# A change to a kernel

A Trainium2 kernel in raw Bass. Each change is traced through the code before it is run; then its result is given, and at the end why.

## The inputs

From the reference program:

~~~python
kernel_name = 'mk_xattn_seq_d2_seqx_r4_7c990b'
~~~

The reference program's inputs, by name, type and shape:

~~~text
x: float32 [8, 256, 512]
ctx_2048: float32 [8, 256, 512]
L0_xattn_theta_w: float32 [128, 256]
L0_xattn_theta_b: float32 [128]
L0_xattn_phi_w: float32 [128, 256]
L0_xattn_phi_b: float32 [128]
L0_xattn_g_w: float32 [128, 256]
L0_xattn_g_b: float32 [128]
L0_xattn_w_w: float32 [256, 128]
L0_xattn_w_b: float32 [256]
L0_xattn_bn_gamma: float32 [256]
L0_xattn_bn_beta: float32 [256]
L0_xattn_bn_mean: float32 [256]
L0_xattn_bn_var: float32 [256]
L1_xattn_ln1_scale: float32 [512]
L1_xattn_ln1_offset: float32 [512]
L1_xattn_wq1: float32 [512, 2048]
L1_xattn_bq1: float32 [2048]
L1_xattn_wk1: float32 [512, 2048]
L1_xattn_bk1: float32 [2048]
L1_xattn_wv1: float32 [512, 2048]
L1_xattn_bv1: float32 [2048]
L1_xattn_wo1: float32 [2048, 512]
L1_xattn_bo1: float32 [512]
L1_xattn_bias_k1: float32 [1, 1, 16, 128]
L1_xattn_bias_v1: float32 [1, 1, 16, 128]
L1_xattn_ln2_scale: float32 [512]
L1_xattn_ln2_offset: float32 [512]
L1_xattn_wq2: float32 [512, 2048]
L1_xattn_bq2: float32 [2048]
L1_xattn_wk2: float32 [512, 2048]
L1_xattn_bk2: float32 [2048]
L1_xattn_wv2: float32 [512, 2048]
L1_xattn_bv2: float32 [2048]
L1_xattn_wo2: float32 [2048, 512]
L1_xattn_bo2: float32 [512]
L1_xattn_bias_k2: float32 [1, 1, 16, 128]
L1_xattn_bias_v2: float32 [1, 1, 16, 128]
L1_xattn_ln_mlp_scale: float32 [512]
L1_xattn_ln_mlp_offset: float32 [512]
L1_xattn_w_fc1: float32 [512, 2048]
L1_xattn_b_fc1: float32 [2048]
L1_xattn_w_fc2: float32 [2048, 512]
L1_xattn_b_fc2: float32 [512]
~~~

## The kernel

This version passes the check below. Parts that the changes do not touch are left out, as marked.

~~~python
from contextlib import ExitStack
import numpy as np
import concourse.bass as bass
from concourse import mybir
F32 = mybir.dt.float32
F32R = mybir.dt.float32r
ALU = mybir.AluOpType
ACT = mybir.ActivationFunctionType
AX = mybir.AxisListType
B, TOK, D = 8, 256, 512
CI = 128
H, K, F = 16, 128, 2048
P = 128
EPS = 1e-5
HALVES = 2
CH = D // P
LAYERS = 2
BODIES = H // 2
MBODIES = F // 256
HBODIES = LAYERS * BODIES
NORMS = LAYERS + 1
SCALE = float(1.0 / np.sqrt(np.float32(K)))
CHUNKS = 4
TILES = B * TOK // P
GROUPS = HBODIES // 2
STEPS = HBODIES * CHUNKS
MSTEPS = MBODIES * CHUNKS
# ... lines 28 to 33 stand in the diff
        for i in range(16):
# ... lines 35 to 41 stand in the diff
        for t in range(TILES):
            out.append(("V", e, t))
            if e == 0 and t in L0_PARTS:
# ... lines 45 to 60 stand in the diff
    return None
def projection(s, h, half):
    return ("q", s, h, half) if s < STEPS else ("f", s - STEPS, h, half)
def slot_order(s, j):
    item = 4 * s + j
    if j in (0, 2):
        first, second = ([projection(s + 1, j // 2, half)] for half in range(2))
    elif j == 1:
# ... lines 69 to 93 stand in the diff
EVERYTHING = FRONT + [a for s, j in SLOTS for a in slot_order(s, j)] + last_order()
def numbered(kinds):
    names = {}
    for what, *a in EVERYTHING:
        if what in kinds:
            names.setdefault((what, *(a[:2] if what in "qf" else a)), len(names))
    return names
UNIT = numbered(("K", "V", "Z", "q", "f", "w", "W"))
KV = numbered(("K", "V"))
VS = numbered(("V",))
HI = numbered(("K", "V", "q"))
GELU = numbered(("f",))
L0 = numbered(("cT", "pg", "th", "M", "WM", "wy"))
TO_V, TO_A = ("cT", "pg"), ("th", "M", "WM", "wy")
def l0_taken(unit, by):
    return sum(u[0] in by for u in list(L0)[:L0[unit] + 1])
L0_LAST = list(L0)[-1]
def bass_xattn(nc, x_in, ctx_in, thw, thb, pgw, pgb, www, bncol, wa, wk, wv, wb, hcol, vrow,
               lncol, f1col, orow, out):
    ctx = ExitStack()
    with ctx:
        def sb(name, shape, dt=F32):
            return ctx.enter_context(nc.sbuf_tensor(name, [P, *shape], dt))
        def sem(name):
            return ctx.enter_context(nc.semaphore(name))
        def f(ap):
            return ap.bitcast(F32)
        def region(name, size):
            return sb(name, [size // 4]), nc.sbuf_base - size
        def at(first, size, *tensors):
            made, where = [], first
            for name, shape, dt in tensors:
                made.append(nc.alloc_sbuf_tensor_at(name, [P, *shape], dt, offset=where))
                where += 4 * int(np.prod(shape))
            assert where <= first + size
            return made
        x = sb("x", [TILES, D])
        assert (nc.sbuf_base - 4 * TILES * D) % 64 == 0
        _, r = region("turned_rows", 65536)
        cT, hT = at(r, 65536, ("cT", [2, CH, 2048], F32R)) + at(r, 65536, ("hT", [2, CH, 2048], F32R))
        raw = [sb(f"raw{i}", [CH, 256]) for i in range(2)]
        _, r = region("weights_a", 16384)
        (wks,) = at(r, 16384, ("wks", [2, CH, 512], F32R))
# ... lines 137 to 143 stand in the diff
        (oT,) = at(r + 8256, 8256, ("oT", [2, 2, 512], F32R))
        _, r = region("block_0", 16512)
        kb0, vb0 = at(r, 8256, ("kb0", [2, 2, 516], F32R)) + at(r + 8256, 8256, ("vb0", [2, 4, 256], F32R))
        xb, pg, th, wm, msb = at(r, 16512, ("xb", [2, D], F32), ("pg", [4, 256], F32), ("th", [D], F32),
                                 ("wm", [TOK], F32), ("msb", [P], F32))
        gT = at(r, 8256, ("gT0", [2, 2, 512], F32R)) + at(r + 8256, 8256, ("gT1", [2, 2, 512], F32R))
        _, r = region("queries", 8192)
        (qT,) = at(r, 8192, ("qT", [2, 2, 512], F32R))
        wth, wpg, www_s, pgb_s = at(r, 8192, ("wth", [2, CI], F32), ("wpg", [2, 2 * CI], F32), ("www_s", [TOK], F32),
# ... lines 153 to 161 stand in the diff
        hc = sb("hc", [4, 34])
        bkx = sb("bkx", [2, 34], F32R)
        lnc = sb("lnc", [2, 3 * CH])
        f1c = sb("f1c", [F // P])
        thb_s = sb("thb_s", [1])
        bnc = sb("bnc", [5, 2])
        bns = sb("bns", [2, 2])
        bnt = sb("bnt", [3, 2])
        minus_half = sb("minus_half", [4])
        stats = sb("stats", [4, 6])
        mv = sb("mv", [TILES, 2])
        vpe = sb("vpe", [TILES])
        rstd = sb("rstd", [TILES])
        nm = sb("nm", [2, 2])
        sums = sb("sums", [2, 2])
        rs = sb("rs", [2, 2])
        kbuf, vbuf = (kb0, kb1), (vb0, vb1)
        kd = nc.dram_tensor("kd", (HBODIES, CHUNKS, P, 2, 2, 516), F32, kind="Internal").ap()
        vd = nc.dram_tensor("vd", (GROUPS, CHUNKS, P, 2, 2, 4, 256), F32, kind="Internal").ap()
        U = ctx.enter_context(nc.psum_tensor("U", [P, RING, 512], F32))
        S = ctx.enter_context(nc.psum_tensor("S", [P, 2, 512], F32))
        T = ctx.enter_context(nc.psum_tensor("T", [P, 512], F32))
        O = ctx.enter_context(nc.psum_tensor("O", [P, 512], F32))
# ... lines 185 to 189 left out
        raw_in, split = ([sem(f"{s}{i}") for i in range(2)] for s in ("raw_in", "split"))
        vrow_in, vb_ready, hi_part = sem("vrow_in"), sem("vb_ready"), sem("hi_part")
        z_unit, z_free_v, z_free_a, z_hi, z_x = (sem("z_" + s) for s in ("unit", "free_v", "free_a", "hi", "x"))
        unit, free, hi, staged = sem("unit"), sem("free"), sem("hi"), sem("staged")
        sent = [sem(f"sent{i}") for i in range(4)]
        k_in, v_in = ([sem(f"{m}_in{i}") for i in range(2)] for m in "kv")
        ln_stats, ln_mv, ln_eps, ln_rstd, ln_z = (sem("ln_" + s) for s in ("stats", "mv", "eps", "rstd", "z"))
        ln_affine, ln_hi, ln_bias, brow_in = (sem(s) for s in ("ln_affine", "ln_hi", "ln_bias", "brow_in"))
        logit, turned, pv = sem("logit"), sem("turned"), sem("pv")
# ... lines 199 to 202 left out
        def bank(*name):
            return U[:, UNIT[name] % RING, :]
# ... lines 205 to 211 left out
            return stage[:, n % 4, :, :].rearrange("p q n -> p (q n)")[:, 0:1024].rearrange("p (g q n) -> p g q n", g=2, q=2)
        def value_slot(part, n):
            return value_slots(n)[:, :, part, :]
        def by_body(ap):
            return ap.rearrange("p (g n) -> p g n", g=2)
        def columns(c):
# ... lines 218 to 223 stand in the diff
        def _(sp):
            def load(i, n, src):
                if n:
                    sp.wait_ge(split[i], n)
                sp.dma_start(raw[i][:], src).then_inc(raw_in[i], 16)
            def load_o(E):
                load(1, use(E), wb[E].rearrange("p c (a n) -> p (c a) n", n=256))
            def load_v(e):
                for i in range(2):
                    load(i, 2 * e + 1, wv[2 * e + i])
                if e:
                    sp.wait_ge(vb_ready, e)
                sp.dma_start(raw_vb[:].rearrange("p a b n -> p (a b) n"),
# ... lines 237 to 245 left out
            def load_k(s):
                if s > 1:
                    sp.wait_ge(logit, 4 * (s - 2) + 4)
                sp.dma_start(f(kbuf[s % 2][:]), kd[s // CHUNKS, s % CHUNKS]).then_inc(k_in[s % 2], 16)
            def load_values(s):
                if s > 1:
                    sp.wait_ge(pv, 4 * (s - 2) + 4)
                sp.dma_start(f(vbuf[s % 2][:]), vd[s // CHUNKS // 2, s % CHUNKS, :, s // CHUNKS % 2]).then_inc(v_in[s % 2], 16)
            for c in range(CHUNKS):
                for t in range(4):
                    sp.dma_start(x[:, 4 * c + t, :], ctx_in[c, t]).then_inc(ctx_in_c[c], 16)
                if c == 0:
                    for i in range(2):
                        load(i, 0, wk[i])
            for src, dst in ((pgw, wpg), (thw, wth), (www, www_s)):
                sp.dma_start(dst[:], src).then_inc(l0_w, 16)
# ... lines 262 to 265 left out
            for what, *a in FRONT:
                if what == "K":
                    e, c, h = a
                    n = KV["K", e, c, h]
                    sp.wait_ge(free, UNIT["K", e, c, h] + 1)
                    sp.dma_start(kd[2 * e + h // 2, c, :, :, h % 2, :], f(stage[:, n % 4, :, :])).then_inc(sent[n % 4], 16)
                    if (c, h) == (2, 0):
                        if e + 1 < GROUPS:
                            for i in range(2):
                                load(i, 2 * e + 2, wk[2 * e + 2 + i])
                        else:
                            load(0, use(0), wa[0])
                            load_o(0)
                    if (c, h) == (3, 2) and 0 < e < GROUPS - 1:
                        load_x(e + 1)
                elif what == "V":
                    e, t = a
                    n = KV["V", e, t]
                    sp.wait_ge(staged, VS["V", e, t] + 1)
                    sp.dma_start(vd[e, t // 4, :, :, :, t % 4, :].rearrange("p g q n -> p (g q) n"),
                                 f(value_slots(n)).rearrange("p g q n -> p (g q) n")).then_inc(sent[n % 4], 16)
                    if t == 8 and e + 1 < GROUPS:
# ... lines 288 to 294 stand in the diff
                        load_k(0)
                        load_values(0)
            for i in range(4):
# ... lines 298 to 317 stand in the diff
                    sp.dma_start(out[c, t], x[:, 4 * c + t, :]).then_inc(stored, 16)
            sp.wait_ge(stored, 16 * TILES)
        @block.gpsimd
        def _(pool):
            pool.memset(ident[:], 0.0).then_inc(ident_zero, 1)
# ... lines 323 to 327 left out
            def halve(i, n, hi_part_of, lo_part_of, source):
                pool.wait_ge(raw_in[i], 16 * (n + 1))
                pool.tensor_copy(hi_part_of, source).then_inc(hi_part, 1)
                casts["done"] += 1
                pool.wait_ge(hi_part, casts["done"])
                pool.tensor_tensor(lo_part_of, source, f(hi_part_of), ALU.subtract).then_inc(split[i], 1)
            def keys(e):
                if e:
                    pool.wait_ge(unit, UNIT["K", e - 1, CHUNKS - 1, 3] + 1)
                for i in range(2):
                    to = slice(i * 256, i * 256 + 256)
                    halve(i, 2 * e, wks[:, 0, :, to], wks[:, 1, :, to], raw[i][:])
            def values(e):
                if e:
                    pool.wait_ge(free, UNIT["V", e - 1, TILES - 1] + 1)
                pool.wait_ge(vrow_in, 16 * (e + 1))
                pool.tensor_tensor(vb[:], raw_vb[:, :, 0, :], raw_vb[:, :, 1, :], ALU.subtract).then_inc(vb_ready, 1)
                for i in range(2):
                    to = slice(i * 256, i * 256 + 256)
                    halve(i, 2 * e + 1, wvs[:, 0, :, to], wvs[:, 1, :, to], raw[i][:])
# ... lines 348 to 370 stand in the diff
                for t in range(4 * c, 4 * c + 4):
                    pool.tensor_scalar(z[:, t % 4, :], x[:, t, :], mv[:, t, 0:1], rstd[:, t:t + 1],
                                       ALU.subtract, ALU.mult).then_inc(ln_z, 1)
            def add_bias(n, c):
                pool.wait_ge(brow_in, n * 16 + 16)
                pool.wait_ge(ln_z, n * TILES + 4 * c + 4)
                for t in range(4 * c, 4 * c + 4):
                    pool.tensor_tensor(x[:, t, :], x[:, t, :], brow[:], ALU.add).then_inc(ln_bias, 1)
            keys(0)
            pool.wait_ge(bn_step, 1)
            pool.tensor_tensor(bnt[:, 1, :], bnt[:, 0, :], minus_half[:, 0:2], ALU.pow).then_inc(bn_rstd, 1)
            for e in range(GROUPS):
                values(e)
                if e + 1 < GROUPS:
# ... lines 385 to 413 stand in the diff
        @block.tensor
        def _(pe):
            def product(o, lhs, rhs, start, stop):
                pe.matmul(o, lhs[0], rhs[0], start=start, stop=False)
                pe.matmul(o, lhs[0], rhs[1], start=False, stop=False)
                return pe.matmul(o, lhs[1], rhs[0], start=False, stop=stop)
            def parts(t, *ix):
                return t[(slice(None), 0, *ix)], t[(slice(None), 1, *ix)]
            def take(*name):
                if UNIT[name] >= RING:
                    pe.wait_ge(free, UNIT[name] - RING + 1)
                return bank(*name)
# ... lines 426 to 435 stand in the diff
                if t == 0:
                    for i in range(2):
                        pe.wait_ge(split[i], 2 * e + 2)
                o = take("V", e, t)
                for ch in range(CH):
                    mm = product(o, parts(cT, ch, slice(t * P, t * P + P)), parts(wvs, ch, slice(0, 512)), ch == 0, ch == CH - 1)
                mm.then_inc(unit, 1)
            def rows(n, c, ch):
                if ch == 0:
                    pe.wait_ge(ln_z, n * TILES + 4 * c + 4)
                o = take("Z", n, c, ch)
                for t in range(4):
                    mm = pe.transpose(o[:, t * P:t * P + P], z[:, t, ch * P:ch * P + P], ident[:])
# ... lines 449 to 470 stand in the diff
                    pe.wait_ge(free, UNIT["f", s, 1] + 1)
# ... lines 472 to 478 stand in the diff
                if b == 0:
                    pe.wait_ge(free, UNIT["q", s, h] + 1)
                if J % 4 == 0:
                    pe.wait_ge(k_in[s % 2], 16 * (s // 2 + 1))
                if J == 0:
                    pe.wait_ge(z_free_a, l0_taken(L0_LAST, TO_A))
                else:
                    pe.wait_ge(exped, J)
                for qt in range(2):
                    q0 = b * 256 + qt * P
                    mm = product(S[:, qt, 0:258], parts(qT, h, slice(q0, q0 + P)),
                                 parts(kbuf[s % 2], h, slice(b * 258, b * 258 + 258)), True, True)
                mm.then_inc(logit, 1)
            def turn(J):
# ... lines 493 to 495 left out
                for tt in range(2):
                    for qt in range(2):
                        at_ = (2 * tt + qt) * P
                        mm = pe.transpose(T[:, at_:at_ + P], probs[:, J % 2, qt, tt * P:tt * P + P], ident[:])
                mm.then_inc(turned, 1)
            def weighted(J):
# ... lines 502 to 507 left out
                for tt in range(2):
                    mm = product(O[:, 0:256], parts(vbuf[s % 2], 2 * b + tt, slice(h * P, h * P + P)),
                                 (PT[:, J % 2, 0, tt * 256:tt * 256 + 256], PT[:, J % 2, 1, tt * 256:tt * 256 + 256]),
                                 tt == 0, tt == 1)
                mm.then_inc(pv, 1)
            def first_attention(what, b, part):
                name = (what, b, part)
                if what == "cT":
# ... lines 516 to 521 left out
                elif what == "M":
                    pe.wait_ge(z_free_v, l0_taken(("pg", b, 1), TO_V))
                elif what == "WM":
                    pe.wait_ge(z_free_a, l0_taken(("M", b, 0), TO_A))
                elif what == "wy" and part == 0:
                    pe.wait_ge(z_free_a, l0_taken(("WM", b, 0), TO_A))
                if L0[name] >= 4:
                    former = list(L0)[L0[name] - 4]
                    if former[0] in TO_V:
                        pe.wait_ge(z_free_v, l0_taken(former, TO_V))
                    else:
                        pe.wait_ge(z_free_a, l0_taken(former, TO_A))
                o = l0_bank(*name)
                if what == "cT":
                    for t in range(4):
                        mm = pe.transpose(o[:, t * P:t * P + P], x[:, 4 * b + t, part * P:part * P + P], ident[:])
                elif what == "pg":
                    for i in range(2):
                        ch = 2 * part + i
                        for tt in range(2):
                            mm = pe.matmul(o[:, i * 256:i * 256 + 256], x[:, 2 * b + tt, ch * P:ch * P + P],
                                           wpg[:, tt, :], start=tt == 0, stop=tt == 1)
                elif what == "th":
                    for tt in range(2):
                        mm = pe.matmul(o, wth[:, tt, :], xb[:, tt, :], start=tt == 0, stop=tt == 1)
                elif what == "M":
                    for ch in range(CH):
                        mm = pe.matmul(o[:, 0:P], pg[:, ch, P:2 * P], pg[:, ch, 0:P], start=ch == 0, stop=ch == CH - 1)
                elif what == "WM":
                    mm = pe.matmul(o[:, 0:TOK], msb[:], www_s[:], start=True, stop=True)
                else:
                    mm = pe.matmul(o, wm[:, part * P:part * P + P], th[:], start=True, stop=True)
                mm.then_inc(z_unit, 1)
            pe.wait_ge(ident_ready, 1)
            for what, *a in EVERYTHING:
# ... lines 557 to 560 left out
                elif what == "Z":
                    rows(*a)
                elif what in ("q", "f"):
                    projected(what, *a)
                elif what in ("w", "W"):
                    output(what, *a)
                elif what == "L":
                    logits(*a)
                elif what == "T":
# ... lines 570 to 576 stand in the diff
            for dst, src in ((thb_s, thb), (bnc, bncol), (hc, hcol), (lnc, lncol), (f1c, f1col)):
                act.dma_start(dst[:], src).then_inc(consts_in, 16)
            act.wait_ge(consts_in, 16 * 5)
            act.activation(bkx[:, 0, :], hc[:, 2, :], ACT.Copy).then_inc(bk_hi, 1)
            act.wait_ge(negated, 2)
            def first_attention(what, b, part):
# ... lines 583 to 587 left out
                if what == "cT":
                    act.activation(cT[:, 0, part, columns(b)], o, ACT.Copy).then_inc(z_hi, 1)
                elif what == "th":
                    act.activation(th[:], o, ACT.Identity, bias=thb_s[:, 0:1]).then_inc(z_free_a, 1)
                elif what == "M":
                    act.activation(msb[:], o[:, 0:P], ACT.Copy, scale=1.0 / D).then_inc(z_free_a, 1)
# ... lines 594 to 606 left out
            def keys(e, c, h):
                n = KV["K", e, c, h]
                act.wait_ge(unit, UNIT["K", e, c, h] + 1)
# ... lines 610 to 613 left out
            def values(e, t):
                n = KV["V", e, t]
                act.wait_ge(free, UNIT["V", e, t] + 1)
                slot_free(n)
                act.activation(value_slot(0, n), by_body(tmp[:, t % 2, :]), ACT.Copy).then_inc(hi, 1)
            def rows(n, c, ch):
                k = (n * CHUNKS + c) * CH + ch
                act.wait_ge(unit, UNIT["Z", n, c, ch] + 1)
                if k > 1:
                    former = [u for u in UNIT if u[0] == "Z"][k - 2]
                    act.wait_ge(free, UNIT[former] + 1)
                else:
                    act.wait_ge(z_x, TILES)
                col = n * CH + ch
                act.activation(aff[:, k % 2, :], bank("Z", n, c, ch), ACT.Identity, bias=lnc[:, 1, col:col + 1],
                               scale=lnc[:, 0, col:col + 1]).then_inc(ln_affine, 1)
                act.wait_ge(ln_affine, k + 1)
                act.activation(hT[:, 0, ch, columns(c)], aff[:, k % 2, :], ACT.Copy).then_inc(ln_hi, 1)
            def queries(s, h):
                at_ = 2 * (s // CHUNKS) + h
                act.wait_ge(unit, UNIT["q", s, h] + 1)
                if s and h == 0:
                    act.wait_ge(logit, 4 * s - 1)
                elif s:
                    act.wait_ge(logit, 4 * s)
                act.activation(qT[:, 0, h, :], bank("q", s, h), ACT.Identity, bias=hc[:, 0, at_:at_ + 1]).then_inc(hi, 1)
            def hidden(m, i):
                at_ = 2 * (m // CHUNKS) + i
                act.wait_ge(unit, UNIT["f", m, i] + 1)
                if m:
                    act.wait_ge(free, UNIT["f", m - 1, i] + 1)
                act.activation(tmp[:, i, :], bank("f", m, i), ACT.Gelu, bias=f1c[:, at_:at_ + 1]).then_inc(gelu, 1)
                if m > 1 and i == 0:
                    act.wait_ge(unit, UNIT["W", m - 2, 3] + 1)
                elif m == 0 and i == 0:
                    act.wait_ge(logit, ITEMS - 4)
                elif m == 1 and i == 0:
                    act.wait_ge(pv, ITEMS - 4)
                act.wait_ge(gelu, GELU["f", m, i] + 1)
                act.activation(gT[m % 2][:, 0, i, :], tmp[:, i, :], ACT.Copy).then_inc(g_hi, 1)
# ... lines 654 to 666 left out
            def turned_hi(J):
                act.wait_ge(turned, J + 1)
                if J > 1:
                    act.wait_ge(pv, J - 1)
# ... lines 671 to 674 left out
            def weighted_hi(J):
                s, b, h = item(J)
                act.wait_ge(pv, J + 1)
# ... lines 678 to 683 left out
            for what, *a in FRONT:
                if what == "K":
                    keys(*a)
                elif what == "V":
                    values(*a)
                elif what == "Z":
                    rows(*a)
                elif what == "q":
                    if a[2] == 1:
# ... lines 693 to 698 stand in the diff
            for s, j in SLOTS:
                J = 4 * s + j
                if j % 2 and s + 1 < STEPS:
                    queries(s + 1, j // 2)
                elif j % 2:
                    hidden(0, j // 2)
# ... lines 705 to 719 stand in the diff
                elif what == "Z":
                    rows(*a)
                elif what == "f" and a[2] == 1:
                    hidden(*a[:2])
        @block.vector
        def _(dve):
            dve.wait_ge(consts_in, 16 * 5)
            dve.tensor_scalar(bnt[:, 0, :], bnc[:, 3, :], EPS, None, ALU.add).then_inc(bn_step, 1)
            dve.tensor_scalar(hc[:, 0, :], hc[:, 0, :], -SCALE, None, ALU.mult).then_inc(negated, 1)
            dve.tensor_scalar(lnc[:, :, 0:LAYERS * CH], lnc[:, :, 0:LAYERS * CH], -SCALE, None, ALU.mult).then_inc(negated, 1)
            dve.wait_ge(negated, 2)
            dve.wait_ge(bk_hi, 1)
            dve.tensor_tensor(bkx[:, 1, :], hc[:, 2, :], f(bkx[:, 0, :]), ALU.subtract).then_inc(bk_lo, 1)
            dve.wait_ge(bk_lo, 1)
            def batch_norm():
                dve.wait_ge(bn_rstd, 1)
                dve.tensor_tensor(bns[:, 0, :], bnc[:, 0, :], bnt[:, 1, :], ALU.mult).then_inc(bn_step, 1)
                dve.tensor_tensor(bnt[:, 2, :], bnc[:, 4, :], bnc[:, 2, :], ALU.subtract).then_inc(bn_step, 1)
                dve.wait_ge(bn_step, 3)
                dve.tensor_tensor(bnt[:, 2, :], bnt[:, 2, :], bns[:, 0, :], ALU.mult).then_inc(bn_step, 1)
                dve.wait_ge(bn_step, 4)
                dve.tensor_tensor(bns[:, 1, :], bnt[:, 2, :], bnc[:, 1, :], ALU.add).then_inc(bn_ready, 1)
            def tile_stats(t):
                dve.bn_stats(stats[:, t % 4, :], x[:, t, :]).then_inc(ln_stats, 1)
            def moments(n, c):
                for t in range(4 * c, 4 * c + 4):
                    dve.wait_ge(ln_stats, n * TILES + t + 1)
# ... lines 747 to 752 stand in the diff
                if what == "cT":
                    dve.wait_ge(z_hi, b * CH + part + 1)
                    dve.tensor_tensor(cT[:, 1, part, columns(b)], o, f(cT[:, 0, part, columns(b)]), ALU.subtract).then_inc(z_free_v, 1)
                elif what == "pg":
                    dve.wait_ge(z_unit, L0[name] + 1)
                    dve.tensor_tensor(pg[:, 2 * part:2 * part + 2, :], o.rearrange("p (a n) -> p a n", a=2),
                                      pgb_s[:].unsqueeze(1).to_broadcast([P, 2, 256]), ALU.add).then_inc(z_free_v, 1)
                elif what == "wy":
                    k = 2 * b + part
                    dve.wait_ge(z_free_a, l0_taken(name, TO_A))
# ... lines 763 to 767 left out
            def keys(e, c, h):
# ... lines 769 to 775 left out
                dve.scalar_tensor_tensor(out=key_slot(1, n), in0=by_batch(bank("K", e, c, h)), scalar=hc[:, 1, at_:at_ + 1],
                                         in1=f(key_slot(0, n)), op0=ALU.add, op1=ALU.subtract).then_inc(free, 1)
            def values(e, t):
# ... lines 779 to 781 left out
                dve.wait_ge(unit, UNIT["V", e, t] + 1)
                dve.tensor_tensor(tmp[:, t % 2, :], bank("V", e, t), vb[:].rearrange("p a n -> p (a n)"), ALU.add).then_inc(free, 1)
                dve.wait_ge(free, UNIT["V", e, t] + 1)
                dve.wait_ge(hi, HI["V", e, t] + 1)
                dve.tensor_tensor(value_slot(1, n), by_body(tmp[:, t % 2, :]), f(value_slot(0, n)), ALU.subtract).then_inc(staged, 1)
            def rows(n, c, ch):
                k = (n * CHUNKS + c) * CH + ch
                dve.wait_ge(ln_hi, k + 1)
                dve.tensor_tensor(hT[:, 1, ch, columns(c)], aff[:, k % 2, :], f(hT[:, 0, ch, columns(c)]), ALU.subtract).then_inc(free, 1)
            def queries(s, h):
                at_ = 2 * (s // CHUNKS) + h
                dve.wait_ge(hi, HI["q", s, h] + 1)
                dve.scalar_tensor_tensor(out=qT[:, 1, h, :], in0=bank("q", s, h), scalar=hc[:, 0, at_:at_ + 1],
                                         in1=f(qT[:, 0, h, :]), op0=ALU.add, op1=ALU.subtract).then_inc(free, 1)
            def hidden(m, i):
                dve.wait_ge(g_hi, GELU["f", m, i] + 1)
                dve.tensor_tensor(gT[m % 2][:, 1, i, :], tmp[:, i, :], f(gT[m % 2][:, 0, i, :]), ALU.subtract).then_inc(free, 1)
            def output(what, s, t):
                tile = 4 * (s % CHUNKS) + t
                if t == 0 and what == "w" and s % (BODIES * CHUNKS) < CHUNKS:
                    dve.wait_ge(ln_bias, s // (BODIES * CHUNKS) * TILES + 4 * (s % CHUNKS) + 4)
                if t == 0 and what == "W" and s < CHUNKS:
                    dve.wait_ge(ln_bias, LAYERS * TILES + 4 * s + 4)
                dve.wait_ge(unit, UNIT[what, s, t] + 1)
                dve.tensor_tensor(x[:, tile, :], x[:, tile, :], bank(what, s, t), ALU.add).then_inc(free, 1)
            def stats_of(s, t):
                dve.wait_ge(free, UNIT["w", s, t] + 1)
                tile_stats(4 * (s % CHUNKS) + t)
            def least_of(J):
                dve.wait_ge(logit, J + 1)
                dve.tensor_reduce(nm[:, J % 2, :], S[:, :, 0:257], AX.X, ALU.min).then_inc(least, 1)
# ... lines 813 to 815 left out
            def turned_lo(J):
                dve.wait_ge(pt_hi, J + 1)
                dve.tensor_tensor(PT[:, J % 2, 1, :], T[:], f(PT[:, J % 2, 0, :]), ALU.subtract).then_inc(pt, 1)
            def weighted_lo(J):
                s, b, h = item(J)
                to = slice(b * 256, b * 256 + 256)
                at_ = 2 * (s // CHUNKS) + h
                dve.wait_ge(o_hi, J + 1)
                dve.scalar_tensor_tensor(out=oT[:, 1, h, to], in0=O[:, 0:256], scalar=hc[:, 3, at_:at_ + 1],
                                         in1=f(oT[:, 0, h, to]), op0=ALU.add, op1=ALU.subtract).then_inc(o_done, 1)
            for k, (what, *a) in enumerate(FRONT):
                if k == CH:
# ... lines 828 to 831 left out
                    values(*a)
                elif what == "Z":
                    rows(*a)
                elif what == "q":
                    if a[2] == 1:
# ... lines 837 to 850 stand in the diff
                if J + 1 < ITEMS:
                    least_of(J + 1)
                if j % 2 and s + 1 < STEPS:
                    queries(s + 1, j // 2)
                elif j % 2:
                    hidden(0, j // 2)
                turned_lo(J)
                if j == 1 and s:
                    output("w", s - 1, 2)
                elif j == 3 and not z_of:
# ... lines 861 to 885 stand in the diff
                    output(what, *a)
                    if (what, *a) == ("w", STEPS - 1, 3):
                        for t in range(4):
                            stats_of(STEPS - 1, t)
                        moments(LAYERS, CHUNKS - 1)
def _laid_out(i):
    a = {k.replace("L0_xattn_", "").replace("L1_xattn_", "L1"): np.ascontiguousarray(v) for k, v in i.items()}
    def col(vec):
        return vec.reshape(-1, P).T
    def heads(*vecs):
        c = col(np.concatenate([v.reshape(-1) for v in vecs]))
        return np.concatenate([c, c[:, :2]], 1)
    def in_groups(w):
        return w.reshape(CH, P, -1, 256).transpose(2, 1, 0, 3)
    def out_groups(w):
        return w.reshape(-1, 2, P, D).transpose(0, 2, 1, 3)
# ... lines 902 to 905 left out
    vr = np.stack([np.concatenate([r.reshape(-1) for r in both(s)]).reshape(HBODIES, 256) for s in ("bv", "bias_v")], 1)
    tiles = (HALVES * 2, 4, P, D)
    lns = [[a[f"L1ln{n}_{s}"] for n in ("1", "2", "_mlp")] for s in ("scale", "offset")]
    return {
# ... lines 910 to 917 left out
        "wa": np.concatenate([q, q[:1]]),
# ... lines 919 to 927 left out
def kernel(**inputs):
# ... lines 929 to 933 left out
    out = nc.dram_tensor("out", (HALVES * 2, 4, P, D), F32, kind="ExternalOutput").ap()
    bass_xattn(nc, *args, out)
    r = run_bass_kernel_spmd(nc, [arrays], core_ids=[0])
    return r.results[0]["out"].reshape(B, TOK, D)
~~~

## The check

Each version is built for the chip and then run in the instruction-level simulator with its race detector on. The run must end, and the outputs must be finite and agree with the reference within bounds. A version can fail by a data race, a semaphore race, a deadlock, NaN or inf, wrong values, a read of memory that it has not written, or a refusal by the build. The simulator fills memory that was never written with NaN and refuses most reads of bytes that still belong to an earlier tile.

## Change 1, to the kernel above

~~~diff
--- before.py
+++ after.py
@@ -28,6 +28,9 @@
 ITEMS = 4 * STEPS
 RING = 4
 L0_PARTS = {1: ("pg", 0), 2: ("pg", 1), 3: ("th", 0), 5: ("M", 0), 7: ("WM", 0), 9: ("wy", 0), 10: ("wy", 1)}
+JOINT = {4: [("Z", 0, 0, 0)], 5: [("Z", 0, 0, 1)], 6: [("Z", 0, 0, 2)], 7: [("Z", 0, 0, 3)],
+         8: [("q", 0, 0, 0), ("q", 0, 0, 1)], 9: [("q", 0, 1, 0), ("q", 0, 1, 1)],
+         10: [("Z", 0, 1, 0)], 11: [("Z", 0, 1, 1)], 12: [("Z", 0, 1, 2), ("L", 0)], 13: [("Z", 0, 1, 3)], 14: [("X", 0)]}
 def front_order():
     out = [("cT", 0, ch) for ch in range(CH)]
     for e in range(GROUPS):
@@ -35,7 +38,7 @@
             c, h = divmod(i, 4)
             out.append(("K", e, c, h))
             if e == 0 and c + 1 < CHUNKS:
-                out.append(("cT", c + 1, h))
+                out += [("cT", c + 1, ch) for ch in ((0, 1), (2,), (3,), ())[h]]
             if e > 0 and i in L0_PARTS:
                 what, part = L0_PARTS[i]
                 out.append((what, e, part))
@@ -45,16 +48,10 @@
                 what, part = L0_PARTS[t]
                 out.append((what, e, part))
             if e == GROUPS - 1:
-                if t % 4 == 3:
-                    c = t // 4
-                    if c == 1:
-                        out += [("q", 0, h, s) for h in range(2) for s in range(2)]
-                    out += [("Z", 0, c, ch) for ch in range(CH)]
-                if t == 9:
-                    out.append(("L", 0))
+                out += JOINT.get(t, [])
     return out
 def norm_at(s):
-    for n in (1, 2):
+    for n in range(NORMS):
         c = s - 2 - (n * BODIES * CHUNKS - CHUNKS)
         if 0 <= c < CHUNKS:
             return n, c
@@ -69,25 +66,30 @@
         first, second = ([("w", s - 1, t)] if s else [] for t in (2, 3))
     else:
         first, second = ([("w", s, t)] for t in (0, 1))
+    rows = [("Z", *norm_at(s), ch) for ch in range(CH)] if norm_at(s) else None
     out = [("L", item + 1)] if item + 1 < ITEMS else []
     out += [("T", item)] + first
+    if rows and j in (1, 3):
+        out.append(rows[0 if j == 1 else 3])
     out += [("P", item - 1)] if item else []
     out += second
-    if norm_at(s) and j in (1, 2):
-        out += [("Z", *norm_at(s), ch) for ch in (2 * j - 2, 2 * j - 1)]
+    if rows and j in (1, 2):
+        out.append(rows[j])
     return out
 def last_order():
     def f(m, i):
         return [("f", m, i, half) for half in range(2)] if m < MSTEPS else []
     def rows(c):
         return [("Z", LAYERS, c, ch) for ch in range(CH)]
-    out = [("P", ITEMS - 1)] + f(1, 0) + [("w", STEPS - 1, 2), ("w", STEPS - 1, 3)] + f(1, 1) + rows(2)
-    for m in range(MSTEPS):
-        if m:
-            out += f(m + 1, 0) + f(m + 1, 1)
-        out += [("W", m, t) for t in range(4)]
-        if m == 1:
-            out += rows(3)
+    def mixed(m, c, before):
+        out = []
+        for t in range(4):
+            out += [rows(c)[ch] for ch in before[t]] + [("W", m, t)]
+        return out
+    out = [("P", ITEMS - 1)] + f(1, 0) + [("w", STEPS - 1, 2), ("w", STEPS - 1, 3)] + f(1, 1)
+    out += mixed(0, 2, ((0,), (1,), (2,), (3,))) + f(2, 0) + f(2, 1) + mixed(1, 3, ((), (0, 1), (2,), (3,)))
+    for m in range(2, MSTEPS):
+        out += f(m + 1, 0) + f(m + 1, 1) + [("W", m, t) for t in range(4)]
     return out
 FRONT = front_order()
 SLOTS = [(s, j) for s in range(STEPS) for j in range(4)]
@@ -137,7 +139,8 @@
         wqs, wos = at(r, 16384, ("wqs", [2, CH, 256], F32R), ("wos", [2, 2, D], F32R))
         _, r = region("weights_b", 16512)
         (wvs,) = at(r, 16512, ("wvs", [2, CH, 512], F32R))
-        kb1, vb1 = at(r, 16512, ("kb1", [2, 2, 516], F32R), ("vb1", [2, 4, 256], F32R))
+        kb1, vb1 = at(r, 8256, ("kb1", [2, 2, 516], F32R)) + at(r + 8256, 8256, ("vb1", [2, 4, 256], F32R))
+        wqs_c, wos_c = at(r, 8256, ("wqs_c", [2, CH, 256], F32R)) + at(r + 8256, 8256, ("wos_c", [2, 2, D], F32R))
         _, r = region("staged", 16512)
         (stage,) = at(r, 16512, ("stage", [4, 2, 516], F32R))
         (PT,) = at(r, 8256, ("PT", [2, 2, 512], F32R))
@@ -153,9 +156,9 @@
                                     ("pgb_s", [2 * CI], F32))
         z = sb("z", [4, D])
         aff = sb("aff", [2, 512])
-        tmp = sb("tmp", [2, 512])
-        vb = sb("vb", [2, 256])
-        raw_vb = sb("raw_vb", [2, 2, 256])
+        _, r = region("spare", 10240)
+        tmp, vb, raw_vb = at(r, 10240, ("tmp", [2, 512], F32), ("vb", [2, 256], F32), ("raw_vb", [2, 2, 256], F32))
+        (wqs_b,) = at(r, 10240, ("wqs_b", [2, CH, 256], F32R))
         probs = sb("probs", [2, 2, 258])
         brow = sb("brow", [D])
         ident = sb("ident", [P])
@@ -218,6 +221,10 @@
             return slice(c * 512, c * 512 + 512)
         def item(J):
             return J // 4, (J % 4) // 2, J % 2
+        def query_weights(E):
+            return wqs if E % 2 == 0 else wqs_b if E < HBODIES else wqs_c
+        def output_weights(E):
+            return wos_c if E > HBODIES and E % 2 else wos
         def use(E):
             return 2 * GROUPS + E
         @block.sync
@@ -288,7 +295,7 @@
                         load_v(e + 1)
                     if t == 12 and e == 0:
                         load_x(1)
-                    if t == 8 and e + 1 == GROUPS:
+                    if t == 2 and e + 1 == GROUPS:
                         sp.wait_ge(z_x, TILES)
                         for i in range(4):
                             sp.wait_ge(sent[i], 16 * 8)
@@ -298,20 +305,23 @@
                 sp.wait_ge(sent[i], 16 * len(KV) // 4)
             load_k(1)
             load_values(1)
+            load(0, use(1), wa[1])
             for E in range(HBODIES):
-                load(0, use(E + 1), wa[E + 1])
                 for c in range(CHUNKS):
                     s = E * CHUNKS + c + 1
                     if 1 < s < STEPS:
                         load_k(s)
                         load_values(s)
+                    if c == 2:
+                        load(0, use(E + 2), wa[E + 2])
                     if c == 1:
                         load_o(E + 1)
                         if E in (1, BODIES + 1):
                             bias_row(1 + E // BODIES)
             for E in range(HBODIES, HBODIES + MBODIES - 1):
-                load(0, use(E + 1), wa[E + 1])
                 load_o(E + 1)
+                if E + 2 < HBODIES + MBODIES:
+                    load(0, use(E + 2), wa[E + 2])
             for c in range(CHUNKS):
                 for t in range(4):
                     sp.wait_ge(free, UNIT["W", MSTEPS - CHUNKS + c, t] + 1)
@@ -348,23 +358,33 @@
             def queries(E):
                 if E == 0:
                     pool.wait_ge(unit, UNIT["K", GROUPS - 1, CHUNKS - 1, 3] + 1)
+                elif E == 1:
+                    pool.wait_ge(staged, len(VS))
                 elif E <= HBODIES:
-                    pool.wait_ge(unit, UNIT["q", E * CHUNKS - 1, 1] + 1)
+                    pool.wait_ge(unit, UNIT["q", (E - 1) * CHUNKS - 1, 1] + 1)
+                elif E == HBODIES + 1:
+                    pool.wait_ge(logit, ITEMS)
                 else:
-                    pool.wait_ge(unit, UNIT["f", (E - HBODIES) * CHUNKS - 1, 1] + 1)
-                halve(0, use(E), wqs[:, 0], wqs[:, 1], raw[0][:])
+                    pool.wait_ge(unit, UNIT["f", (E - 1 - HBODIES) * CHUNKS - 1, 1] + 1)
+                w = query_weights(E)
+                halve(0, use(E), w[:, 0], w[:, 1], raw[0][:])
             def outputs(E):
                 if E == 0:
                     pool.wait_ge(unit, UNIT["K", GROUPS - 1, CHUNKS - 1, 3] + 1)
                 elif E <= HBODIES:
                     pool.wait_ge(unit, UNIT["w", E * CHUNKS - 1, 3] + 1)
+                elif E == HBODIES + 1:
+                    pool.wait_ge(pv, ITEMS)
                 else:
-                    pool.wait_ge(unit, UNIT["W", (E - HBODIES) * CHUNKS - 1, 3] + 1)
-                halve(1, use(E), wos[:, 0], wos[:, 1], raw[1][:].rearrange("p (c a) n -> p c (a n)", c=2))
-            def normalise(n, c):
+                    pool.wait_ge(unit, UNIT["W", (E - 1 - HBODIES) * CHUNKS - 1, 3] + 1)
+                w = output_weights(E)
+                halve(1, use(E), w[:, 0], w[:, 1], raw[1][:].rearrange("p (c a) n -> p c (a n)", c=2))
+            def deviation(n, c):
                 own = slice(4 * c, 4 * c + 4)
                 pool.wait_ge(ln_eps, CHUNKS * n + c + 1)
                 pool.tensor_tensor(rstd[:, own], vpe[:, own], minus_half[:], ALU.pow).then_inc(ln_rstd, 1)
+            def normalise(n, c):
+                deviation(n, c)
                 if (n, c) != (0, 0):
                     pool.wait_ge(unit, UNIT["Z", n if c else n - 1, (c - 1) % CHUNKS, CH - 1] + 1)
                 pool.wait_ge(ln_rstd, CHUNKS * n + c + 1)
@@ -385,29 +405,32 @@
                     keys(e + 1)
             normalise(0, 0)
             queries(0)
+            outputs(0)
             normalise(0, 1)
-            outputs(0)
+            add_bias(0, 0)
             normalise(0, 2)
-            add_bias(0, 0)
+            queries(1)
             normalise(0, 3)
             for c in range(1, CHUNKS):
                 add_bias(0, c)
             for E in range(HBODIES):
                 last = E % BODIES == BODIES - 1
                 n = 1 + E // BODIES
+                if E:
+                    queries(E + 1)
                 if last:
                     normalise(n, 0)
-                queries(E + 1)
-                if last:
                     normalise(n, 1)
                     add_bias(n, 0)
                     normalise(n, 2)
                 outputs(E + 1)
                 if last:
-                    add_bias(n, 1)
-                    normalise(n, 3)
-                    add_bias(n, 2)
-                    add_bias(n, 3)
+                    if n < LAYERS:
+                        normalise(n, 3)
+                    else:
+                        deviation(n, 3)
+                    for c in range(1, CHUNKS):
+                        add_bias(n, c)
             for E in range(HBODIES, HBODIES + MBODIES - 1):
                 queries(E + 1)
                 outputs(E + 1)
@@ -426,10 +449,10 @@
             def keys(e, c, h):
                 if c == 0 and h % 2 == 0:
                     pe.wait_ge(split[h // 2], 2 * e + 1)
-                if e == 0 and h == 0:
-                    pe.wait_ge(z_free_v, l0_taken(("cT", c, CH - 1), TO_V))
                 o = take("K", e, c, h)
                 for ch in range(CH):
+                    if e == 0 and h == 0:
+                        pe.wait_ge(z_free_v, l0_taken(("cT", c, ch), TO_V))
                     mm = product(o, parts(wks, ch, slice(h * P, h * P + P)), parts(cT, ch, columns(c)), ch == 0, ch == CH - 1)
                 mm.then_inc(unit, 1)
             def values(e, t):
@@ -449,22 +472,23 @@
                 mm.then_inc(unit, 1)
             def projected(what, s, h, half):
                 c = s % CHUNKS
+                E = s // CHUNKS + (HBODIES if what == "f" else 0)
+                fresh = s % (BODIES * CHUNKS) < CHUNKS
                 if half == 0:
                     if c == 0 and h == 0:
-                        pe.wait_ge(split[0], use(s // CHUNKS + (HBODIES if what == "f" else 0)) + 1)
-                    if h == 0 and what == "q" and s % (BODIES * CHUNKS) < CHUNKS:
-                        pe.wait_ge(free, UNIT["Z", s // (BODIES * CHUNKS), c, CH - 1] + 1)
-                    if h == 0 and what == "f" and s < CHUNKS:
-                        pe.wait_ge(free, UNIT["Z", LAYERS, c, CH - 1] + 1)
+                        pe.wait_ge(split[0], use(E) + 1)
                     take(what, s, h)
+                if h == 0 and fresh:
+                    pe.wait_ge(free, UNIT["Z", E // BODIES, c, 2 * half + 1] + 1)
                 o = bank(what, s, h)
                 for ch in (2 * half, 2 * half + 1):
-                    mm = product(o, parts(wqs, ch, slice(h * P, h * P + P)), parts(hT, ch, columns(c)), ch == 0, ch == CH - 1)
+                    mm = product(o, parts(query_weights(E), ch, slice(h * P, h * P + P)), parts(hT, ch, columns(c)), ch == 0, ch == CH - 1)
                 if half == 1:
                     mm.then_inc(unit, 1)
             def output(what, s, t):
+                E = s // CHUNKS + (HBODIES if what == "W" else 0)
                 if s % CHUNKS == 0 and t == 0:
-                    pe.wait_ge(split[1], use(s // CHUNKS + (HBODIES if what == "W" else 0)) + 1)
+                    pe.wait_ge(split[1], use(E) + 1)
                 if what == "w" and t in (0, 2):
                     pe.wait_ge(o_done, 4 * s + t + 2)
                 if what == "W" and t == 0:
@@ -472,7 +496,7 @@
                 o = take(what, s, t)
                 src = oT if what == "w" else gT[s % 2]
                 for h in range(2):
-                    mm = product(o, parts(src, h, slice(t * P, t * P + P)), parts(wos, h, slice(0, D)), h == 0, h == 1)
+                    mm = product(o, parts(src, h, slice(t * P, t * P + P)), parts(output_weights(E), h, slice(0, D)), h == 0, h == 1)
                 mm.then_inc(unit, 1)
             def logits(J):
                 s, b, h = item(J)
@@ -570,7 +594,7 @@
                     turn(*a)
                 elif what == "P":
                     weighted(*a)
-                else:
+                elif what != "X":
                     first_attention(what, *a)
         @block.scalar
         def _(act):
@@ -693,6 +717,7 @@
                         queries(*a[:2])
                 elif what == "L":
                     exponentials(0)
+                elif what == "X":
                     divided(0)
                 else:
                     first_attention(what, *a)
@@ -705,15 +730,15 @@
                 turned_hi(J)
                 if J + 1 < ITEMS:
                     exponentials(J + 1)
-                z_of = norm_at(s) if j > 1 else None
-                if z_of:
-                    rows(*z_of, 2 * j - 4)
+                z_of = norm_at(s)
+                if z_of and j > 1:
+                    rows(*z_of, j - 1)
                 if J:
                     weighted_hi(J - 1)
                 if J + 1 < ITEMS:
                     divided(J + 1)
-                if z_of:
-                    rows(*z_of, 2 * j - 3)
+                if z_of and j in (1, 3):
+                    rows(*z_of, 0 if j == 1 else 3)
             for what, *a in last_order():
                 if what == "P":
                     weighted_hi(*a)
@@ -747,6 +772,12 @@
                     dve.bn_aggr(mv[:, t, :], stats[:, t % 4, :]).then_inc(ln_mv, 1)
                 dve.wait_ge(ln_mv, n * TILES + 4 * c + 4)
                 dve.tensor_scalar(vpe[:, 4 * c:4 * c + 4], mv[:, 4 * c:4 * c + 4, 1], EPS, None, ALU.add).then_inc(ln_eps, 1)
+            def normalise(n, c):
+                dve.wait_ge(ln_rstd, CHUNKS * n + c + 1)
+                dve.wait_ge(unit, UNIT["Z", n, c - 1, CH - 1] + 1)
+                for t in range(4 * c, 4 * c + 4):
+                    dve.tensor_scalar(z[:, t % 4, :], x[:, t, :], mv[:, t, 0:1], rstd[:, t:t + 1],
+                                      ALU.subtract, ALU.mult).then_inc(ln_z, 1)
             def first_attention(what, b, part):
                 name = (what, b, part)
                 o = l0_bank(*name)
@@ -837,14 +868,16 @@
                         queries(*a[:2])
                 elif what == "L":
                     least_of(0)
+                elif what == "X":
                     inverted(0)
                 else:
                     first_attention(what, *a)
             for s, j in SLOTS:
                 J = 4 * s + j
-                z_of = norm_at(s) if j > 1 else None
-                measured = norm_at(s + 1)
+                z_of, z_former, measured = norm_at(s), norm_at(s - 1), norm_at(s + 1) if s else None
                 if j == 0 and s:
+                    if z_former:
+                        rows(*z_former, 3)
                     output("w", s - 1, 1)
                 elif j == 2 and s:
                     output("w", s - 1, 3)
@@ -861,25 +894,28 @@
                     output("w", s, 0)
                 if J + 1 < ITEMS:
                     inverted(J + 1)
-                if z_of:
-                    rows(*z_of, 2 * j - 4)
+                if z_of and j > 1:
+                    rows(*z_of, j - 1)
                 if J:
                     weighted_lo(J - 1)
-                if z_of:
-                    rows(*z_of, 2 * j - 3)
-                    if j == 3:
-                        output("w", s, 0)
-                if measured:
-                    for t in ((0,), (1,), (2, 3), ())[j]:
+                if z_of and j == 1:
+                    rows(*z_of, 0)
+                if z_of and j == 3:
+                    output("w", s, 0)
+                if measured and s > 1:
+                    for t in ((0, 1), (2,), (3,), ())[j]:
                         stats_of(s - 1, t)
-                    if j == 3:
+                    if j == 2:
                         moments(*measured)
+            rows(*norm_at(STEPS - 1), 3)
             output("w", STEPS - 1, 1)
             for what, *a in last_order():
                 if what == "P":
                     weighted_lo(*a)
                 elif what == "Z":
                     rows(*a)
+                    if tuple(a) == (LAYERS, CHUNKS - 2, CH - 1):
+                        normalise(LAYERS, CHUNKS - 1)
                 elif what == "f" and a[2] == 1:
                     hidden(*a[:2])
                 elif what in ("w", "W"):
~~~

### Trace

1. Hunks in order.
 - `JOINT` places `Z`, `q`, `L`, `X` in the tail of FRONT. `cT` is emitted as (0,1),(2),(3),().
 - `norm_at` now covers n=0. `slot_order`/`last_order` spread `Z` among `w`/`W`.
 - SBUF: `kb1`/`vb1` split, `wqs_c`/`wos_c` over them, `wqs_b` over `tmp`,`vb`,`raw_vb`.
 - Helpers `query_weights`, `output_weights`.
 - SP: block loads at t==2, `wa[E+2]` at c==2.
 - Pool: new waits, `deviation`, new order.
 - PE: per-`ch` waits on `cT` and on Z.
 - ACT: `X`, row places.
 - DVE: `normalise`, row places, `moments` at j==2.

2. Coverage of norms. STEPS=64, BODIES=8. n=0 gives c=s+2, so s=0→(0,2), s=1→(0,3). n=1 gives s=30..33; n=2 gives s=62,63 (c=0,1). JOINT holds (0,0),(0,1); `last_order` holds (2,2),(2,3). Each Z appears once, in increasing k, so `[u for u in UNIT if u[0]=="Z"][k-2]` names the right former one. `norm_at(-1)` yields (0,1) as `z_former`, but it is used only under `j == 0 and s`. `measured` at s=0 is None. Closed.

3. Does DVE increment `free` in UNIT order? For a norm step the PE numbers: q(s+1,0), w(s-1,2), Z0, w(s-1,3), Z1, q(s+1,1), Z2, w(s,0), Z3, w(s,1). DVE: j=1 queries, w2, Z0; j=2 w3 at the start, then Z1; j=3 queries, Z2, w(s,0); next j=0 Z3, w1. Identical. At s=63 the tail is `rows(*norm_at(STEPS - 1), 3)`, w(63,1), then `last_order` item by item. Equal.

4. Does the four-bank ring lock in a slot? Step s=1: Z(0,3,1) needs q(2,0) freed, which DVE does early in slot (1,1); its inputs are already issued. Z2 in (1,2) needs Z0, done by ACT and DVE at the end of (1,1). Z3 in (1,3) needs Z1, done in (1,2). q(2,0,1) in slot (1,0) needs free Z(0,2,3), which DVE does at the start of (1,0) after ACT's end of (0,3). ACT's preceding `divided(4)` depends on L(4) and `inverted(4)`, both earlier. No cycle.

5. hT lies over cT. Z(0,0,*) follow V(7,4..7), and V(7,0..3), the readers of columns 0–511, precede them. ACT waits `unit` for Z, and the Trainium skill states matmuls complete in program order, so those reads have ended. Z(0,1,*) follow V(7,10..13); tiles 4–7 are past. Z(0,2) comes after all V. Safe. The q products wait on free Z 1 for ch 0,1 and Z 3 for ch 2,3.

6. The early load at t==2. `kb0`/`vb0` lie over `xb`,`pg`,`th`,`wm`,`msb`. `sp.wait_ge(z_x, TILES)` follows all `wy`; `sent[i] >= 128` covers the 32 stores K0 and V0, eight per slot. The wait needs nothing SP has yet to send for V(7,3..). It ends. L(0) at t==12 has its k_in, and q(0,0) comes at t==8.

7. `wqs_b`: 8192 bytes over 10240. Is anything still reading `tmp`? `queries(1)` waits `staged >= len(VS)`=128; DVE's subtract follows ACT's `hi`, so tmp, vb are idle; Pool's last read of raw_vb is covered too, since DVE had waited for its `vb_ready`. On the other end, ACT's `hidden(0,0)` writes tmp after unit f(0,0), which is later than q(63,1), the last reader of E=15. E=16 uses `wqs`. Both directions are ordered.

8. `wqs_c`/`wos_c`: 8192 each in 8256. E=17 waits `logit >= 256` and `pv >= 256`, after the last reads of kb1 and vb1 (s=63). E=18 goes to wqs after f(3,1) and to wos after W(3,3); E=19 to wqs_c after f(7,1). For E=2..16 the wait is q((E-1)*4-1,1), the last step of E-2. `outputs` for E≤16 keeps one buffer and waits w(4E-1,3). Right indices.

9. raw[0] loads: wa[0] in FRONT, wa[1] after it, 2..17 in the E loop, 18..23 after. `load` waits split≥use(E+2), meaning `queries(E+1)` ended. At E=8, c=2 SP waits queries(9), which is behind `add_bias(1,3)` and `normalise(1,3)`, needing Z(1,2,3) at slot (32,3). load_k(35) has already been issued, so PE arrives. At E=0 it waits queries(1), whose raw came before. No hang.

10. Pool order for layer 0: `normalise(0,2)` needs Z(0,1,3) (t=13); `queries(1)` needs the V tail; `normalise(0,3)` needs Z(0,2,3) in (0,3), before Z(0,3,0) in (1,1). DVE's w(1,0) needs add_bias(0,1), which follows and depends on nothing later. The load of brow for n=0 stands in a left-out line; every printed SP line after FRONT starts lacks it, so nothing shows it late.
 For n=1: outputs(8) waits w(31,3) in (32,1), before `normalise(1,3)`; its ln_eps 8 comes at s=32, j=2. Consistent.

11. Tail, n=2. `normalise(2,2)` needs ln_eps 11 (s=63, j=2) and Z(2,1,3). outputs(16) waits w(63,3); `deviation(2,3)` waits ln_eps 12 from DVE right after w(63,3). DVE `normalise(2,3)` waits ln_rstd 12 and unit Z(2,2,3). Then add_bias 1..3 proceed: W(1,0) waits ln_bias 40, reached without W. Can `ln_z`, now raised by Pool and DVE, be met by the wrong increments? DVE's four come only after Z(2,2,3), which PE issued after ln_z≥44, all of Pool's; so 44 and 48 are unambiguous. z is free because unit Z(2,2,3) covers all its readers. mv was awaited through ln_mv, x through `free` in `stats_of`.

12. `stats`: at j=0 tiles 0,1 after w(s-1,1) at the slot's start; j=1 tile 2 after w2; j=2 tile 3 after w3, then moments. Each waits its own `free`. Next chunk's bn_stats follow the ln_mv wait. Holds.

13. `cT`: K(c,0) waits per ch; cT(c+1,3) is emitted at K(c,2), before K(c+1,0), and the three engines follow FRONT. `X` increments nothing on PE; ACT and DVE both move divided/inverted, so order is kept. T(0) comes after X. The first gT uses (logit and pv at ITEMS-4) are unaffected by kb1's split. The operands of the new DVE op are SBUF fp32 with fp32 pointer scalars, allowed.

14. Weighing: no fault was followed to failure. The riskiest new access is Pool's write of wqs_b over tmp/vb, closed by `pool.wait_ge(staged, len(VS))`, with the return closed by ACT's wait on unit f(0,0). Second is the shared `ln_z`, closed by DVE's wait on unit Z(2,2,3). The forecast is a pass, with left-out lines as the residue.

Verdict before the run: it passes the check (chance of passing: 86 in 100).

### Result

The version passed the check. It also gave the right result on a Trainium2 chip.

## Why change 1 passed

A near version deadlocked:

~~~text
DeadlockException: Deadlock detected!
simulate(): machine quiescent with 50 timeline(s) still parked — deadlock:
  core 0 I-1046: parked on SemWait { wait: SyncWait { sync_type: semaphore, id: 118, ant_name: Some("split0"), wait_mode: sem_ge_imm, wait_value: Some(34), wait_reg: None }, receive_overhead_ns: 0 }
  core 0 I-14901: parked on SemWait { wait: SyncWait { sync_type: semaphore, id: 129, ant_name: Some("free"), wait_mode: sem_ge_imm, wait_value: Some(684), wait_reg: None }, receive_overhead_ns: 29 }
~~~

From that version to this one:

~~~diff
--- before.py
+++ after.py
@@ -915,4 +915,6 @@
                 elif what == "Z":
                     rows(*a)
+                    if tuple(a) == (LAYERS, CHUNKS - 2, CH - 1):
+                        normalise(LAYERS, CHUNKS - 1)
                 elif what == "f" and a[2] == 1:
                     hidden(*a[:2])
@@ -923,5 +925,4 @@
                             stats_of(STEPS - 1, t)
                         moments(LAYERS, CHUNKS - 1)
-                        normalise(LAYERS, CHUNKS - 1)
 def _laid_out(i):
     a = {k.replace("L0_xattn_", "").replace("L1_xattn_", "L1"): np.ascontiguousarray(v) for k, v in i.items()}
~~~

The easiest place to break is the last layer norm, where DVE itself computes chunk 3 in `normalise(LAYERS, CHUNKS - 1)`. That function waits for `UNIT["Z", n, c - 1, CH - 1]`, that is unit `Z(2,2,3)`. PE can issue it only while DVE keeps freeing ring banks.

The line that keeps it right is `if tuple(a) == (LAYERS, CHUNKS - 2, CH - 1):`. The call comes after DVE's `rows` for `Z(2,2,3)`, so that unit is already finished.

The near version made the call right after `moments(LAYERS, CHUNKS - 1)`. Counted from the code, the units before `last_order()` number 680, so `f(1,0)`, `w(63,2)`, `w(63,3)`, `f(1,1)` are 680 to 683 and `W(0,1)` is 687. DVE had freed 683 units and then parked, with `f(1,1)` still to free. `W(0,1)` needs 687 - 4 + 1 = 684, the value in the message, so I-14901 is likely that PE wait. `Z(2,2,3)` is unit 690, behind it.

The other line is likely SP's `load(0, use(18))`, which needs 34 on `split0`. Pool would be in `add_bias(2,3)`, waiting for `ln_z` 48 from DVE, and so short of `queries(17)`.

The rule comes from the code: DVE must not wait for a unit whose bank depends on its own later `free`.

The trace in hindsight. The forecast was right. Step 11 decided it, but only in part. It noted that "DVE `normalise(2,3)` waits ln_rstd 12 and unit Z(2,2,3)", and it closed the shared `ln_z` and the reuse of `z`. It did not ask whether DVE's own later `free` increments are needed before PE can reach that unit, which is what the near version got wrong. Steps 3 and 4 tested that ring for the slots only; in the tail, step 3 checked just the order. Step 14 ranked `wqs_b` and `ln_z` as riskiest. Step 10 rests on left-out lines for the first `brow` load; the passing run settles that, and the buffer overlays of steps 7 and 8, for the simulator, and the chip result was right too.

To carry over. When work moves to an engine that also frees a ring of banks, count which units it has freed at the call and check that the unit it waits for can be issued with only those.
